# A change to a kernel

A Trainium2 kernel in Tile for eight cores. Each change is traced through the code before it is run; then its result is given, and at the end why.

## The kernel

This version passes the check below. Lines that stand in the diff are not repeated here, as marked.

~~~python
# ... lines 1 to 11 stand in the diff
NB = 4
E = 7
# ... lines 14 to 19 stand in the diff
    t = pool.tile([128, n], F32, name=f"rs_t{tag}")
    nc.vector.tensor_scalar(out=v[:], in0=var, scalar1=1e-5, scalar2=None, op0=ALU.add)
    nc.vector.tensor_scalar(
        out=y[:].bitcast(I32), in0=v[:].bitcast(I32), scalar1=1, scalar2=None, op0=ALU.logical_shift_right
    )
    nc.vector.tensor_scalar(
        out=y[:].bitcast(I32), in0=y[:].bitcast(I32), scalar1=-1.0, scalar2=float(0x5F3759DF), op0=ALU.mult, op1=ALU.add
# ... lines 27 to 69 stand in the diff
            nc.sync.dma_start(out=t[:], in_=ap.rearrange("(k p) n -> p k n", p=128))
            W[key] = t
# ... lines 72 to 285 stand in the diff
                if rank:
                    phys = logical_to_physical_core_id(base, arm.node_id_4)
# ... lines 288 to 302 stand in the diff
~~~

## The check

Each version is built for the chip and then run in the instruction-level simulator with its race detector on. The run must end, and the outputs must be finite and agree with the reference within bounds. A version can fail by a data race, a semaphore race, a deadlock, NaN or inf, wrong values, a read of memory that it has not written, or a refusal by the build. The simulator fills memory that was never written with NaN and refuses most reads of bytes that still belong to an earlier tile. Tile gives a tile its slot at its first write; tiles of one tag take their slots in the order in which the code first writes them, while other ready work may be reordered; a deadlock over slots is found when the kernel is built.

## Change 1, to the kernel above

~~~diff
--- before.py
+++ after.py
@@ -1,11 +1,14 @@
+from contextlib import ExitStack
 import concourse.bass as bass
 import concourse.tile as tile
-from concourse import mybir
+from concourse import dve_ops, mybir
 from concourse.libnrt import PhysicalAddress, logical_to_physical_core_id
 from concourse.replica_groups import get_dma_mask_from_physical
 F32 = mybir.dt.float32
 BF16 = mybir.dt.bfloat16
 I32 = mybir.dt.int32
+U32 = mybir.dt.uint32
+U16 = mybir.dt.uint16
 ACTF = mybir.ActivationFunctionType
 ALU = mybir.AluOpType
 AX = mybir.AxisListType
@@ -14,6 +17,7 @@
 def input_shard_spec():
     ax = ("core_a", "core_b", "hbm")
     return {"x": (ax, None, None), "ctx_512": (ax, None, None)}
+KLIM = 200.0
 def rsqrt(nc, pool, var, n, tag):
     v = pool.tile([128, n], F32, name=f"rs_v{tag}")
     y = pool.tile([128, n], F32, name=f"rs_y{tag}")
@@ -27,43 +31,41 @@
     )
     for _ in range(3):
         nc.vector.tensor_tensor(out=t[:], in0=y[:], in1=y[:], op=ALU.mult)
-        nc.vector.tensor_tensor(out=t[:], in0=t[:], in1=v[:], op=ALU.mult)
-        nc.vector.tensor_scalar(out=t[:], in0=t[:], scalar1=-0.5, scalar2=1.5, op0=ALU.mult, op1=ALU.add)
-        nc.vector.tensor_tensor(out=y[:], in0=y[:], in1=t[:], op=ALU.mult)
+        nc.vector.scalar_tensor_tensor(out=t[:], in0=t[:], scalar=-0.5, in1=v[:], op0=ALU.mult, op1=ALU.mult)
+        nc.vector.scalar_tensor_tensor(out=y[:], in0=t[:], scalar=1.5, in1=y[:], op0=ALU.add, op1=ALU.mult)
     return y
 def kernel(tc: tile.TileContext, ins: dict, outs: list) -> None:
     nc = tc.nc
     x, ctx = ins["x"], ins["ctx_512"]
     out = outs[0]
-    from contextlib import ExitStack
     with ExitStack() as st:
         const = st.enter_context(tc.tile_pool(name="const", bufs=1))
         wpool = st.enter_context(tc.tile_pool(name="w", bufs=1))
+        small = st.enter_context(tc.tile_pool(name="small", bufs=2))
+        psp = st.enter_context(tc.tile_pool(name="psp", bufs=1, space=bass.MemoryType.PSUM))
         work = st.enter_context(tc.tile_pool(name="work", bufs=2))
-        xs, cs = [], []
+        def pt(shape, dt, name):
+            return psp.tile(shape, dt, name=name, tag="pt", bufs=2)
+        def pbig(shape, name):
+            return psp.tile(shape, F32, name=name, tag="big", bufs=2)
+        def pacc(name):
+            return psp.tile([128, 2, 512], F32, name=name, tag="acc", bufs=1)
+        call = const.tile([128, NB, 128], BF16, name="call")
+        nc.sync.dma_start(out=call[:], in_=ctx[:, :, :].rearrange("b t d -> t b d"))
+        xs = []
         for b in range(NB):
             xt = const.tile([128, 512], BF16, name=f"x{b}")
-            nc.sync.dma_start(out=xt[:], in_=x[b])
+            (nc.scalar if b % 2 == 0 else nc.sync).dma_start(out=xt[:], in_=x[b])
             xs.append(xt)
-            ct = const.tile([128, 128], BF16, name=f"c{b}")
-            nc.scalar.dma_start(out=ct[:], in_=ctx[b])
-            cs.append(ct)
+        wr = const.tile([128, 4, 8], BF16, name="wr")
+        nc.gpsimd.memset(wr[:], 0.0)
+        nc.scalar.dma_start(out=wr[:, :, 0:E], in_=ins["L0_ffn_Wr"][:, :].rearrange("(k p) e -> p k e", p=128))
         gts = const.tile([128, 2], BF16, name="gts")
-        nc.scalar.dma_start(out=gts[:, 0:1], in_=ins["g_xattn"][:].partition_broadcast(128))
-        nc.scalar.dma_start(out=gts[:, 1:2], in_=ins["g_ffn"][:].partition_broadcast(128))
-        rb = const.tile([128, 2, E], BF16, name="rb")
-        nc.scalar.dma_start(out=rb[:, 0, :], in_=ins["L0_ffn_br"][:].partition_broadcast(128))
-        nc.scalar.dma_start(out=rb[:, 1, :], in_=ins["L0_ffn_gate_bias"][:].partition_broadcast(128))
-        wr = const.tile([128, 4, E], BF16, name="wr")
-        nc.scalar.dma_start(out=wr[:], in_=ins["L0_ffn_Wr"][:, :].rearrange("(k p) e -> p k e", p=128))
-        bst = const.tile([64, 128], BF16, name="bst")
-        nc.scalar.dma_start(out=bst[0:28, :], in_=ins["L0_ffn_bup"][:, :].rearrange("e (k p) -> (e k) p", p=128))
-        nc.scalar.dma_start(out=bst[28:32, :], in_=ins["L0_ffn_bsu"][:].rearrange("(k p) -> k p", p=128))
-        nc.scalar.dma_start(out=bst[32:60, :], in_=ins["L0_ffn_bgate"][:, :].rearrange("e (k p) -> (e k) p", p=128))
-        nc.scalar.dma_start(out=bst[60:64, :], in_=ins["L0_ffn_bsg"][:].rearrange("(k p) -> k p", p=128))
-        bdn = const.tile([8, 512], BF16, name="bdn")
-        nc.scalar.dma_start(out=bdn[0:7, :], in_=ins["L0_ffn_bdown"][:, :])
-        nc.scalar.dma_start(out=bdn[7:8, :], in_=ins["L0_ffn_bsd"][:].rearrange("(o h) -> o h", o=1))
+        nc.gpsimd.dma_start(out=gts[:, 0:1], in_=ins["g_xattn"][:].partition_broadcast(128))
+        nc.gpsimd.dma_start(out=gts[:, 1:2], in_=ins["g_ffn"][:].partition_broadcast(128))
+        rbb = const.tile([128, 2, E], BF16, name="rbb")
+        nc.gpsimd.dma_start(out=rbb[:, 0, :], in_=ins["L0_ffn_br"][:].partition_broadcast(128))
+        nc.gpsimd.dma_start(out=rbb[:, 1, :], in_=ins["L0_ffn_gate_bias"][:].partition_broadcast(128))
         W = {}
         def load_w(key, ap):
             t = wpool.tile([128, 4, 512], BF16, name=f"w_{key[0]}_{key[1]}")
@@ -72,214 +74,380 @@
         load_w(("u", 7), ins["L0_ffn_Wsu"][:, :])
         load_w(("g", 7), ins["L0_ffn_Wsg"][:, :])
         load_w(("d", 7), ins["L0_ffn_Wsd"][:, :])
+        bst = const.tile([64, 128], BF16, name="bst")
+        nc.gpsimd.dma_start(out=bst[0:28, :], in_=ins["L0_ffn_bup"][:, :].rearrange("e (k p) -> (e k) p", p=128))
+        nc.gpsimd.dma_start(out=bst[28:32, :], in_=ins["L0_ffn_bsu"][:].rearrange("(k p) -> k p", p=128))
+        nc.gpsimd.dma_start(out=bst[32:60, :], in_=ins["L0_ffn_bgate"][:, :].rearrange("e (k p) -> (e k) p", p=128))
+        nc.gpsimd.dma_start(out=bst[60:64, :], in_=ins["L0_ffn_bsg"][:].rearrange("(k p) -> k p", p=128))
+        bdn = const.tile([16, 512], BF16, name="bdn")
+        nc.gpsimd.memset(bdn[:], 0.0)
+        nc.gpsimd.dma_start(out=bdn[0:7, :], in_=ins["L0_ffn_bdown"][:, :])
+        nc.gpsimd.dma_start(out=bdn[7:8, :], in_=ins["L0_ffn_bsd"][:].rearrange("(o h) -> o h", o=1))
         for e in range(E):
             load_w(("u", e), ins["L0_ffn_Wup"][e])
             load_w(("g", e), ins["L0_ffn_Wgate"][e])
             load_w(("d", e), ins["L0_ffn_Wdown"][e])
+        def iota(shape, pattern, cm, name, dt=F32, base=0):
+            t = const.tile(shape, dt, name=name)
+            nc.gpsimd.iota(t[:], pattern=pattern, base=base, channel_multiplier=cm, allow_small_or_imprecise_dtypes=True)
+            return t
+        onesb = const.tile([128, 256], BF16, name="onesb")
+        nc.vector.memset(onesb[:], 1.0)
+        ident = const.tile([128, 128], BF16, name="ident")
+        nc.gpsimd.affine_select(
+            out=ident[:], in_=onesb[:, 0:128], pattern=[[-1, 128]], compare_op=ALU.is_equal, fill=0.0, base=0,
+            channel_multiplier=1)
         xnp, cp, vvs = [], [], []
-        for i in range(2):
-            t = const.tile([128, 2, 4, 4, 32], BF16, name=f"xnp{i}")
-            nc.gpsimd.memset(t[:], 0.0)
+        for b in range(NB):
+            t = const.tile([128, 8, 32], BF16, name=f"cp{b}")
+            nc.gpsimd.memset(t[:], 1.0)
+            nc.gpsimd.tensor_copy(t[:, :, 0:16], call[:, b, :].rearrange("p (k d) -> p k d", d=16))
+            cp.append(t)
+            t = const.tile([128, 8, 17], BF16, name=f"vv{b}")
+            nc.gpsimd.memset(t[:], 1.0)
+            nc.gpsimd.tensor_copy(t[:, :, 0:16], call[:, b, :].rearrange("p (k d) -> p k d", d=16))
+            vvs.append(t)
+            t = const.tile([128, 2, 4, 4, 32], BF16, name=f"xnp{b}")
+            nc.vector.memset(t[:], 0.0)
             xnp.append(t)
-            t = const.tile([128, 8, 32], BF16, name=f"cp{i}")
-            nc.gpsimd.memset(t[:], 0.0)
-            cp.append(t)
-            t = const.tile([128, 8, 17], BF16, name=f"vv{i}")
-            nc.gpsimd.memset(t[:], 1.0)
-            vvs.append(t)
-        idf = const.tile([128, 128], F32, name="idf")
-        ident = const.tile([128, 128], BF16, name="ident")
-        nc.gpsimd.memset(idf[:], 1.0)
+        ksq = const.tile([128, NB * 128], F32, name="ksq")
+        cflat = call[:].rearrange("p b d -> p (b d)")
+        nc.gpsimd.tensor_tensor(out=ksq[:], in0=cflat, in1=cflat, op=ALU.mult)
+        kn = const.tile([128, 32], F32, name="kn")
+        nc.vector.tensor_reduce(out=kn[:], in_=ksq[:].rearrange("p (k d) -> p k d", d=16), axis=AX.X, op=ALU.add)
+        kok = const.tile([128, 32], BF16, name="kok")
+        nc.vector.tensor_scalar(out=kok[:], in0=kn[:], scalar1=KLIM, scalar2=None, op0=ALU.is_le)
+        pf = pt([128, 32], F32, "pf")
+        nc.tensor.matmul(pf[:], lhsT=onesb[:, 0:128], rhs=kok[:], start=True, stop=True)
+        kmin = const.tile([128, 1], F32, name="kmin")
+        nc.vector.tensor_reduce(out=kmin[:], in_=pf[:], axis=AX.X, op=ALU.min)
+        kflag = const.tile([128, 1], I32, name="kflag")
+        nc.vector.tensor_scalar(out=kflag[:], in0=kmin[:], scalar1=127.5, scalar2=None, op0=ALU.is_lt)
+        ub = const.tile([128, 128], BF16, name="ub")
         nc.gpsimd.affine_select(
-            out=idf[:], in_=idf[:], pattern=[[-1, 128]], compare_op=ALU.is_equal, fill=0.0, base=0, channel_multiplier=1
-        )
-        nc.vector.tensor_copy(ident[:], idf[:])
+            out=ub[:], in_=onesb[:, 0:128], pattern=[[1, 128]], compare_op=ALU.is_gt, fill=0.0, base=0,
+            channel_multiplier=-1)
+        nc.vector.scalar_tensor_tensor(
+            out=ub[:], in0=ident[:], scalar=-1024.0, in1=ub[:], op0=ALU.mult, op1=ALU.add)
+        iota8 = iota([128, 8], [[1, 8]], 0, "iota8")
+        iota256 = iota([128, 256], [[1, 256]], 0, "iota256")
+        slot = iota([128, 2], [[128, 2]], 1, "slot")
+        sel = const.tile([16, E, 128], BF16, name="sel")
+        nc.gpsimd.memset(sel[:], 1.0)
+        nc.gpsimd.affine_select(
+            out=sel[:], in_=sel[:], pattern=[[-1, E], [0, 128]], compare_op=ALU.is_equal, fill=0.0, base=-8,
+            channel_multiplier=1)
+        rb = const.tile([128, 2, 8], F32, name="rb")
+        nc.vector.memset(rb[:], -1.0e30)
+        nc.vector.tensor_copy(rb[:, :, 0:E], rbb[:])
         tg = const.tile([128, 2], F32, name="tg")
         nc.scalar.activation(tg[:], gts[:], ACTF.Tanh)
-        nc.vector.tensor_scalar(out=tg[:, 1:2], in0=tg[:, 1:2], scalar1=0.5, scalar2=None, op0=ALU.mult)
-        bdn2 = const.tile([8, 512], BF16, name="bdn2")
-        nc.vector.tensor_scalar(out=bdn2[:], in0=bdn[:], scalar1=2.0, scalar2=None, op0=ALU.mult)
-        iota8 = const.tile([128, 8], F32, name="iota8")
-        nc.gpsimd.iota(iota8[:], pattern=[[1, 8]], base=0, channel_multiplier=0, allow_small_or_imprecise_dtypes=True)
         bT = const.tile([128, 64], F32, name="bT")
-        bTh = const.tile([128, 64], F32, name="bTh")
-        x1 = [const.tile([128, 512], F32, name=f"x1_{b}") for b in range(NB)]
-        xn2T = const.tile([128, 4, NB, 128], BF16, name="xn2T")
-        wts = [const.tile([128, 8], F32, name=f"wts{b}") for b in range(NB)]
-        wtT = const.tile([8, NB, 128], BF16, name="wtT")
-        with ExitStack() as ps1:
-            ps_s = ps1.enter_context(tc.tile_pool(name="ps_s", bufs=2, space=bass.MemoryType.PSUM))
-            ps_t = ps1.enter_context(tc.tile_pool(name="ps_t", bufs=2, space=bass.MemoryType.PSUM))
-            ps_o = ps1.enter_context(tc.tile_pool(name="ps_o", bufs=1, space=bass.MemoryType.PSUM))
-            pb = ps_t.tile([128, 64], BF16, name="pb", tag="pt")
-            nc.tensor.transpose(pb[:], bst[:], ident[0:64, 0:64])
-            nc.vector.tensor_copy(bT[:], pb[:])
-            nc.vector.tensor_scalar(out=bTh[:], in0=pb[:], scalar1=0.5, scalar2=None, op0=ALU.mult)
-            mv = const.tile([128, NB, 2], F32, name="mv")
+        pb = pt([128, 64], BF16, "pb")
+        nc.tensor.transpose(pb[:], bst[:], ident[0:64, 0:64])
+        nc.vector.tensor_copy(bT[:], pb[:])
+        ggs = []
+        for i in range(3):
+            t = const.tile([128, 4, 256], BF16, name=f"gg{i}")
+            nc.gpsimd.memset(t[:], 0.0)
+            ggs.append(t)
+        x1s = [const.tile([128, 2, 512], F32, name=f"x1_{g}") for g in range(2)]
+        xns = [const.tile([128, 2, 512], BF16, name=f"xn_{g}") for g in range(2)]
+        xTs = [const.tile([128, 4, 256], BF16, name=f"xT{g}") for g in range(2)]
+        posm = [const.tile([128, 2, 8], F32, name=f"posm{g}") for g in range(2)]
+        wpb = [const.tile([128, 2, 16], BF16, name=f"wpb{g}") for g in range(2)]
+        wpT = [const.tile([16, 2, 128], BF16, name=f"wpT{g}") for g in range(2)]
+        cnts = [const.tile([128, 2, 8], I32, name=f"cnt{g}") for g in range(2)]
+        mv = const.tile([128, NB, 2], F32, name="mv")
+        for b in range(NB):
+            bs = small.tile([128, 6], F32, name="bs")
+            nc.vector.bn_stats(bs[:], xs[b][:])
+            nc.vector.bn_aggr(mv[:, b, :], bs[:])
+        rstd = rsqrt(nc, const, mv[:, :, 1], NB, "a")
+        for b in range(NB):
+            for s in range(2):
+                nc.vector.tensor_scalar(
+                    out=xnp[b][:, s, :, :, 0:16].rearrange("p g k d -> p k g d"),
+                    in0=xs[b][:, s * 256 : s * 256 + 256].rearrange("p (k g d) -> p k g d", g=4, d=16),
+                    scalar1=mv[:, b, 0:1], scalar2=rstd[:, b : b + 1], op0=ALU.subtract, op1=ALU.mult,
+                )
+        def qk_transposes(b):
+            kT = work.tile([128, 2, 128], BF16, name="kT")
+            qT = work.tile([128, 2, 4, 128], BF16, name="qT")
+            pk = pt([128, 2, 128], BF16, "pk")
+            for s in range(2):
+                nc.tensor.transpose(pk[:, s, :], cp[b][:, s * 4 : s * 4 + 4, :].rearrange("p k d -> p (k d)"), ident[:])
+            nc.vector.tensor_copy(kT[:], pk[:])
+            pq = pt([128, 2, 4, 128], BF16, "pq")
+            for s in range(2):
+                for g in range(4):
+                    nc.tensor.transpose(pq[:, s, g, :], xnp[b][:, s, g].rearrange("p k d -> p (k d)"), ident[:])
+            nc.vector.tensor_copy(qT[:], pq[:])
+            return kT, qT
+        flag = nc.values_load(kflag[0:1, 0:1], min_val=0, max_val=1)
+        with tc.If(flag > 0):
             for b in range(NB):
-                bs = work.tile([128, 6], F32, name="bs")
-                nc.vector.bn_stats(bs[:], xs[b][:])
-                nc.vector.bn_aggr(mv[:, b, :], bs[:])
-            rstd = rsqrt(nc, const, mv[:, :, 1], NB, "a")
-            for b in range(NB):
-                xn, cx, vv = xnp[b % 2], cp[b % 2], vvs[b % 2]
+                kT, qT = qk_transposes(b)
                 for s in range(2):
-                    nc.vector.tensor_scalar(
-                        out=xn[:, s, :, :, 0:16].rearrange("p g k d -> p k g d"),
-                        in0=xs[b][:, s * 256 : s * 256 + 256].rearrange("p (k g d) -> p k g d", g=4, d=16),
-                        scalar1=mv[:, b, 0:1], scalar2=rstd[:, b : b + 1], op0=ALU.subtract, op1=ALU.mult,
-                    )
-                nc.gpsimd.tensor_copy(cx[:, :, 0:16], cs[b][:].rearrange("p (k d) -> p k d", d=16))
-                nc.gpsimd.tensor_copy(vv[:, :, 0:16], cs[b][:].rearrange("p (k d) -> p k d", d=16))
-                kT = work.tile([128, 2, 128], BF16, name="kT")
-                qT = work.tile([128, 2, 4, 128], BF16, name="qT")
-                pk = ps_t.tile([128, 2, 128], BF16, name="pk", tag="pt")
-                for s in range(2):
-                    nc.tensor.transpose(pk[:, s, :], cx[:, s * 4 : s * 4 + 4, :].rearrange("p k d -> p (k d)"), ident[:])
-                nc.vector.tensor_copy(kT[:], pk[:])
-                pq = ps_t.tile([128, 2, 4, 128], BF16, name="pq", tag="pt")
-                for s in range(2):
-                    for g in range(4):
-                        nc.tensor.transpose(pq[:, s, g, :], xn[:, s, g].rearrange("p k d -> p (k d)"), ident[:])
-                    nc.vector.tensor_copy(qT[:, s], pq[:, s])
-                P = work.tile([128, 8, 4, 128], BF16, name="P")
-                for s in range(2):
-                    for jp in range(2):
-                        sc = ps_s.tile([128, 2, 512], F32, name="sc")
-                        for jj in range(2):
-                            j = jp * 2 + jj
-                            nc.tensor.matmul(
-                                sc[:, jj, :], lhsT=kT[32 * j : 32 * j + 16, s, :],
-                                rhs=qT[32 * j : 32 * j + 16, s].rearrange("p g t -> p (g t)"), start=True, stop=True,
-                            )
-                        k0 = s * 4 + jp * 2
-                        nc.scalar.activation(
-                            P[:, k0 : k0 + 2].rearrange("p a g t -> p a (g t)"), sc[:], ACTF.Exp, scale=0.25
-                        )
-                ao = work.tile([128, 512], F32, name="ao")
-                rec = work.tile([128, 32], F32, name="rec")
-                for hf in range(2):
-                    po = ps_o.tile([128, 16, 17], F32, name="po")
-                    for kk in range(4):
+                    mneg = small.tile([128, 4, 4], F32, name="mneg")
+                    for j in range(4):
+                        ps = pt([128, 4, 128], F32, "ps")
                         for g in range(4):
                             nc.tensor.matmul(
-                                po[:, kk * 4 + g, :], lhsT=P[:, hf * 4 + kk, g, :], rhs=vv[:, hf * 4 + kk, :],
-                                start=True, stop=True,
-                            )
-                    r = rec[:, hf * 16 : hf * 16 + 16]
-                    nc.vector.reciprocal(r, po[:, :, 16])
-                    nc.vector.tensor_scalar(out=r, in0=r, scalar1=tg[:, 0:1], scalar2=None, op0=ALU.mult)
-                    nc.vector.tensor_tensor(
-                        out=ao[:, hf * 256 : hf * 256 + 256].rearrange("p (h d) -> p h d", d=16),
-                        in0=po[:, :, 0:16], in1=r.unsqueeze(2).to_broadcast([128, 16, 16]), op=ALU.mult,
+                                ps[:, g, :], lhsT=qT[32 * j : 32 * j + 16, s, g, :], rhs=kT[32 * j : 32 * j + 16, s, :],
+                                start=True, stop=True)
+                        nc.vector.tensor_reduce(out=mneg[:, :, j], in_=ps[:], axis=AX.X, op=ALU.max)
+                    nc.vector.tensor_scalar(
+                        out=xnp[b][:, s, :, :, 16], in0=mneg[:], scalar1=-1.0, scalar2=None, op0=ALU.mult)
+        def attention(b):
+            kT, qT = qk_transposes(b)
+            P = work.tile([128, 8, 512], BF16, name="P")
+            for s in range(2):
+                for jp in range(2):
+                    sc = pbig([128, 2, 512], "sc")
+                    for jj in range(2):
+                        j = jp * 2 + jj
+                        nc.tensor.matmul(
+                            sc[:, jj, :], lhsT=kT[32 * j : 32 * j + 17, s, :],
+                            rhs=qT[32 * j : 32 * j + 17, s].rearrange("p g t -> p (g t)"), start=True, stop=True,
+                        )
+                    k0 = s * 4 + jp * 2
+                    nc.scalar.activation(P[:, k0 : k0 + 2, :], sc[:], ACTF.Exp, scale=0.25)
+            pa = pacc("po")
+            po = pa[:, :, 0:272].rearrange("p f (h d) -> p f h d", d=17)
+            for k in range(8):
+                for g in range(4):
+                    nc.tensor.matmul(
+                        po[:, k // 4, (k % 4) * 4 + g, :], lhsT=P[:, k, g * 128 : (g + 1) * 128],
+                        rhs=vvs[b][:, k, :], start=True, stop=True,
                     )
-                nc.vector.tensor_tensor(out=x1[b][:], in0=ao[:], in1=xs[b][:], op=ALU.add)
-                bs2 = work.tile([128, 6], F32, name="bs2")
-                mv2 = work.tile([128, 2], F32, name="mv2")
-                nc.vector.bn_stats(bs2[:], x1[b][:])
-                nc.vector.bn_aggr(mv2[:], bs2[:])
-                rs2 = rsqrt(nc, work, mv2[:, 1:2], 1, "b")
-                xn2 = work.tile([128, 512], BF16, name="xn2")
+            rec = small.tile([128, 2, 16], F32, name="rec")
+            nc.vector.reciprocal(rec[:], po[:, :, :, 16])
+            nc.vector.tensor_scalar(out=rec[:], in0=rec[:], scalar1=tg[:, 0:1], scalar2=None, op0=ALU.mult)
+            ao = work.tile([128, 512], F32, name="ao")
+            nc.vector.tensor_tensor(
+                out=ao[:].rearrange("p (f h d) -> p f h d", f=2, d=16),
+                in0=po[:, :, :, 0:16], in1=rec[:].unsqueeze(3).to_broadcast([128, 2, 16, 16]), op=ALU.mult,
+            )
+            nc.gpsimd.tensor_tensor(out=x1s[b // 2][:, b % 2, :], in0=ao[:], in1=xs[b][:], op=ALU.add)
+        def ln2_router(g):
+            x1, xT = x1s[g], xTs[g]
+            mv2 = small.tile([128, 2, 2], F32, name="mv2")
+            for t in range(2):
+                bs2 = small.tile([128, 6], F32, name="bs2")
+                nc.vector.bn_stats(bs2[:], x1[:, t, :])
+                nc.vector.bn_aggr(mv2[:, t, :], bs2[:])
+            rs2 = rsqrt(nc, small, mv2[:, :, 1], 2, "b")
+            pg = pt([128, 2, 8], F32, "pg")
+            for t in range(2):
+                xn2 = xns[g][:, t, :]
                 nc.vector.tensor_scalar(
-                    out=xn2[:], in0=x1[b][:], scalar1=mv2[:, 0:1], scalar2=rs2[:],
+                    out=xn2, in0=x1[:, t, :], scalar1=mv2[:, t, 0:1], scalar2=rs2[:, t : t + 1],
                     op0=ALU.subtract, op1=ALU.mult,
                 )
-                px = ps_t.tile([128, 4, 128], BF16, name="px", tag="pt")
+                px = pt([128, 4, 128], BF16, "px")
                 for k in range(4):
                     nc.tensor.transpose(px[:, k, :], xn2[:, k * 128 : (k + 1) * 128], ident[:])
-                nc.vector.tensor_copy(xn2T[:, :, b, :], px[:])
-                pg = ps_t.tile([128, E], F32, name="pg", tag="pt")
+                nc.vector.tensor_copy(xT[:, :, t * 128 : (t + 1) * 128], px[:])
+            for t in range(2):
                 for k in range(4):
-                    nc.tensor.matmul(pg[:], lhsT=xn2T[:, k, b, :], rhs=wr[:, k, :], start=(k == 0), stop=(k == 3))
-                gate = work.tile([128, 8], F32, name="gate")
-                bg = work.tile([128, 8], F32, name="bg")
-                nc.vector.memset(gate[:, 7:8], -3.0e38)
-                nc.vector.memset(bg[:, 7:8], -3.0e38)
-                nc.vector.tensor_tensor(out=gate[:, 0:7], in0=pg[:], in1=rb[:, 0, :], op=ALU.add)
-                nc.vector.tensor_tensor(out=bg[:, 0:7], in0=gate[:, 0:7], in1=rb[:, 1, :], op=ALU.add)
-                mx = work.tile([128, 8], F32, name="mx")
-                mi = work.tile([128, 8], mybir.dt.uint32, name="mi")
-                nc.vector.max_with_indices(mx[:], mi[:], bg[:])
-                mif = work.tile([128, 2], F32, name="mif")
-                nc.vector.tensor_copy(mif[:], mi[:, 0:2])
-                oh = work.tile([128, 2, 8], F32, name="oh")
-                gs = work.tile([128, 2], F32, name="gs")
-                junk = work.tile([128, 2, 8], F32, name="junk")
-                for i in range(2):
-                    nc.vector.tensor_scalar(
-                        out=oh[:, i, :], in0=iota8[:], scalar1=mif[:, i : i + 1], scalar2=None, op0=ALU.is_equal
+                    nc.tensor.matmul(
+                        pg[:, t, :], lhsT=xT[:, k, t * 128 : (t + 1) * 128], rhs=wr[:, k, :],
+                        start=(k == 0), stop=(k == 3),
                     )
-                    nc.vector.tensor_tensor(out=junk[:, i, :], in0=oh[:, i, :], in1=gate[:], op=ALU.mult)
-                nc.vector.tensor_reduce(out=gs[:], in_=junk[:], axis=AX.X, op=ALU.add)
-                d = work.tile([128, 2], F32, name="d")
+            gate = small.tile([128, 2, 8], F32, name="gate")
+            bg = small.tile([128, 2, 8], F32, name="bg")
+            nc.vector.tensor_tensor(
+                out=gate[:], in0=pg[:], in1=rb[:, 0:1, :].to_broadcast([128, 2, 8]), op=ALU.add)
+            nc.vector.tensor_tensor(
+                out=bg[:], in0=gate[:], in1=rb[:, 1:2, :].to_broadcast([128, 2, 8]), op=ALU.add)
+            mx = small.tile([128, 2, 8], F32, name="mx")
+            mi = small.tile([128, 2, 8], U32, name="mi")
+            for t in range(2):
+                nc.vector.max_with_indices(mx[:, t, :], mi[:, t, :], bg[:, t, :])
+            mif = small.tile([128, 2, 2], F32, name="mif")
+            nc.vector.tensor_copy(mif[:], mi[:, :, 0:2])
+            oh = small.tile([128, 2, 2, 8], F32, name="oh")
+            nc.vector.tensor_tensor(
+                out=oh[:].rearrange("p t i e -> p (t i) e"), in0=iota8[:].unsqueeze(1).to_broadcast([128, 4, 8]),
+                in1=mif[:].rearrange("p t i -> p (t i)").unsqueeze(2).to_broadcast([128, 4, 8]), op=ALU.is_equal,
+            )
+            M = small.tile([128, 2, 8], BF16, name="M")
+            nc.vector.tensor_tensor(out=M[:], in0=oh[:, :, 0, :], in1=oh[:, :, 1, :], op=ALU.add)
+            pp = pt([128, 3, 8], F32, "pp")
+            nc.tensor.matmul(pp[:, 2, :], lhsT=onesb[:, 0:128], rhs=M[:, 0, :], start=True, stop=False)
+            nc.tensor.matmul(pp[:, 2, :], lhsT=onesb[:, 0:128], rhs=M[:, 1, :], start=False, stop=True)
+            nc.tensor.matmul(pp[:, 0, :], lhsT=ub[:], rhs=M[:, 0, :], start=True, stop=True)
+            nc.tensor.matmul(pp[:, 1, :], lhsT=ub[:], rhs=M[:, 1, :], start=True, stop=False)
+            nc.tensor.matmul(pp[:, 1, :], lhsT=onesb[:, 0:128], rhs=M[:, 0, :], start=False, stop=True)
+            big = small.tile([128, 8], F32, name="bigc")
+            nc.vector.tensor_scalar(out=cnts[g][:, 0, :], in0=pp[:, 2, :], scalar1=1.0, scalar2=None, op0=ALU.max)
+            nc.vector.tensor_scalar(
+                out=big[:], in0=pp[:, 2, :], scalar1=128.5, scalar2=511.0, op0=ALU.is_gt, op1=ALU.mult)
+            nc.vector.tensor_scalar(out=cnts[g][:, 1, :], in0=big[:], scalar1=1.0, scalar2=None, op0=ALU.add)
+            nc.vector.tensor_scalar(out=posm[g][:], in0=pp[:, 0:2, :], scalar1=1024.0, scalar2=None, op0=ALU.add)
+            nc.vector.tensor_copy(wpb[g][:, :, 8:16], posm[g][:])
+            Mh = small.tile([128, 2, 8], F32, name="Mh")
+            nc.vector.tensor_scalar(out=Mh[:], in0=M[:], scalar1=0.5, scalar2=None, op0=ALU.mult)
+            mg = small.tile([128, 2, 8], F32, name="mg")
+            nc.vector.tensor_tensor(out=mg[:], in0=Mh[:], in1=gate[:], op=ALU.mult)
+            gs = small.tile([128, 2], F32, name="gs")
+            nc.vector.tensor_reduce(out=gs[:], in_=mg[:], axis=AX.X, op=ALU.add)
+            z = small.tile([128, 2, 8], F32, name="z")
+            nc.vector.tensor_tensor(
+                out=z[:], in0=gate[:], in1=gs[:].unsqueeze(2).to_broadcast([128, 2, 8]), op=ALU.subtract)
+            nc.scalar.activation(z[:], z[:], ACTF.Tanh)
+            nc.vector.scalar_tensor_tensor(
+                out=wpb[g][:, :, 0:8], in0=z[:], scalar=1.0, in1=Mh[:], op0=ALU.add, op1=ALU.mult)
+            nc.vector.memset(wpb[g][:, :, 7:8], 1.0)
+            pw = pt([16, 2, 128], BF16, "pw")
+            for t in range(2):
+                nc.tensor.transpose(pw[:, t, :], wpb[g][:, t, :], ident[:])
+            nc.vector.tensor_copy(wpT[g][:], pw[:])
+        regs = {}
+        def load_regs(g):
+            for e in range(E):
+                c = cnts[g]
+                n = nc.tensor.value_load(c[0:1, 0, e : e + 1], min_val=1, max_val=256)
+                n2 = nc.tensor.value_load(c[0:1, 1, e : e + 1], min_val=1, max_val=512)
+                r, r2 = nc.tensor.shape_register(g * 14 + 2 * e), nc.tensor.shape_register(g * 14 + 2 * e + 1)
+                nc.tensor.move_shape([r, r2], [[(1, n)], [(1, n2)]])
+                regs["pe", g, e], regs["pe2", g, e] = r, r2
+                n = nc.scalar.value_load(c[0:1, 0, e : e + 1], min_val=1, max_val=256)
+                r = nc.scalar.shape_register(g * 7 + e)
+                nc.scalar.move_shape([r], [[(1, n)]])
+                regs["act", g, e] = r
+                n = nc.vector.value_load(c[0:1, 0, e : e + 1], min_val=1, max_val=256)
+                n2 = nc.vector.value_load(c[0:1, 1, e : e + 1], min_val=1, max_val=512)
+                if g == 0:
+                    regs["rv", e] = [nc.vector.shape_register(3 * e + k) for k in range(3)]
+                r = regs["rv", e]
+                nc.vector.move_shape(r, [[(1, n), (256, 4)], [(1, n2)], [(1, n)]])
+                regs["dve", g, e], regs["dve2", g, e], regs["dve1", g, e] = r
+        def dyn(ap, key, g, e):
+            return ap if e == 7 else ap.shape_from_register(regs[key, g, e])
+        state = {}
+        def stage_d(i, g, e):
+            s = state[i] = {}
+            if e == 7:
+                s["x"] = xTs[g]
+                return
+            S = work.tile([128, 2, 256], BF16, name="S", bufs=3)
+            for t in range(2):
+                nc.gpsimd.tensor_scalar(
+                    out=S[:, t, :], in0=iota256[:], scalar1=posm[g][:, t, e : e + 1], scalar2=None, op0=ALU.is_equal)
+            ps = pt([128, 512], F32, "pst")
+            nc.tensor.matmul(
+                ps[:, 0:256], lhsT=sel[:, e, :], rhs=wpT[g][:].rearrange("p t c -> p (t c)"), start=True, stop=True)
+            for c in range(2):
+                for t in range(2):
+                    nc.tensor.matmul(
+                        ps[:, 256 + c : 257 + c], lhsT=S[:, t, c * 128 : (c + 1) * 128], rhs=wpb[g][:, t, e : e + 1],
+                        start=(t == 0), stop=(t == 1))
+            ST = work.tile([128, 2, 256], BF16, name="ST", bufs=4)
+            for c in range(2):
                 nc.vector.tensor_scalar(
-                    out=d[:, 0:1], in0=gs[:, 0:1], scalar1=gs[:, 1:2], scalar2=0.5, op0=ALU.subtract, op1=ALU.mult
-                )
-                nc.vector.tensor_scalar(out=d[:, 1:2], in0=d[:, 0:1], scalar1=-1.0, scalar2=None, op0=ALU.mult)
-                nc.scalar.activation(d[:], d[:], ACTF.Tanh)
-                nc.vector.tensor_scalar(out=d[:], in0=d[:], scalar1=0.5, scalar2=0.5, op0=ALU.mult, op1=ALU.add)
-                w0 = work.tile([128, 8], F32, name="w0")
-                nc.vector.tensor_scalar(out=w0[:], in0=oh[:, 0, :], scalar1=d[:, 0:1], scalar2=None, op0=ALU.mult)
-                nc.vector.scalar_tensor_tensor(
-                    out=wts[b][:], in0=oh[:, 1, :], scalar=d[:, 1:2], in1=w0[:], op0=ALU.mult, op1=ALU.add
-                )
-                nc.vector.memset(wts[b][:, 7:8], 1.0)
-                wb = work.tile([128, 8], BF16, name="wb")
-                nc.vector.tensor_copy(wb[:], wts[b][:])
-                nc.vector.tensor_scalar(out=wts[b][:], in0=wts[b][:], scalar1=tg[:, 1:2], scalar2=None, op0=ALU.mult)
-                pw = ps_t.tile([8, 128], BF16, name="pw", tag="pt")
-                nc.tensor.transpose(pw[:], wb[:], ident[:])
-                nc.vector.tensor_copy(wtT[:, b, :], pw[:])
-        res = const.tile([128, NB, 512], BF16, name="res")
-        with ExitStack() as ps2:
-            ps_u = ps2.enter_context(tc.tile_pool(name="ps_u", bufs=2, space=bass.MemoryType.PSUM))
-            ps_g = ps2.enter_context(tc.tile_pool(name="ps_g", bufs=2, space=bass.MemoryType.PSUM))
-            ps_d = ps2.enter_context(tc.tile_pool(name="ps_d", bufs=2, space=bass.MemoryType.PSUM))
-            for e in [7, 0, 1, 2, 3, 4, 5, 6]:
-                u = work.tile([128, 4, 512], BF16, name="u")
-                g = work.tile([128, 4, 512], BF16, name="g")
-                for m in range(4):
-                    pu = ps_u.tile([128, 512], F32, name="pu")
+                    out=ST[:, c, :], in0=ps[:, 0:256], scalar1=slot[:, c : c + 1], scalar2=None, op0=ALU.is_equal)
+            pr = small.tile([128, 2], F32, name="pr", bufs=4)
+            nc.vector.tensor_copy(pr[:], ps[:, 256:258])
+            px = pbig([128, 4, 256], "pxg")
+            for m in range(4):
+                for t in range(2):
+                    nc.tensor.matmul(
+                        dyn(px[:, m, :], "pe", g, e), lhsT=xns[g][:, t, m * 128 : (m + 1) * 128],
+                        rhs=dyn(S[:, t, :], "pe", g, e), start=(t == 0), stop=(t == 1))
+            xg = work.tile([128, 4, 256], BF16, name="xg")
+            nc.vector.tensor_copy(dyn(xg[:], "dve", g, e), dyn(px[:], "dve", g, e))
+            s["x"], s["ST"], s["pr"] = xg, ST, pr
+        def ffn_up(i, g, e, kind, src):
+            p = pbig([128, 4, 256], "p" + kind)
+            for m in range(4):
+                for k in range(4):
+                    nc.tensor.matmul(
+                        dyn(p[:, m, :], "pe", g, e), lhsT=W[kind, e][:, k, m * 128 : (m + 1) * 128],
+                        rhs=dyn(src[:, k, :], "pe", g, e), start=(k == 0), stop=(k == 3))
+            return p
+        def stage_u(i, g, e):
+            s = state[i]
+            p = ffn_up(i, g, e, "u", s["x"])
+            s["u"] = work.tile([128, 4, 256], BF16, name="u")
+            for m in range(4):
+                nc.vector.tensor_scalar(
+                    out=dyn(s["u"][:, m, :], "dve1", g, e), in0=dyn(p[:, m, :], "dve1", g, e),
+                    scalar1=bT[:, e * 4 + m : e * 4 + m + 1], scalar2=None, op0=ALU.add)
+        def stage_g(i, g, e):
+            s = state[i]
+            p = ffn_up(i, g, e, "g", s["u"])
+            sg = work.tile([128, 4, 256], BF16, name="sg")
+            for m in range(4):
+                nc.scalar.activation(
+                    dyn(sg[:, m, :], "act", g, e), dyn(p[:, m, :], "act", g, e), ACTF.Silu,
+                    bias=bT[:, 32 + e * 4 + m : 33 + e * 4 + m])
+            s["gg"] = gg = ggs[i % 3]
+            if e == 7:
+                nc.vector.tensor_tensor(out=gg[:], in0=sg[:], in1=s["u"][:], op=ALU.mult)
+            else:
+                nc.vector.custom_op(
+                    dve_ops.TENSOR_TENSOR_REDUCE, out=dyn(gg[:], "dve", g, e), in0=dyn(sg[:], "dve", g, e),
+                    in1=dyn(s["u"][:], "dve", g, e), s0=0.0, s1=1.0)
+        def first(g):
+            if g in accs:
+                return False
+            accs[g] = pacc(f"acc{g}")
+            return True
+        accs = {}
+        def stage_dn(i, g, e):
+            s = state[i]
+            gg = s["gg"]
+            if e == 7:
+                st0 = first(g)
+                for t in range(2):
                     for k in range(4):
                         nc.tensor.matmul(
-                            pu[:], lhsT=W["u", e][:, k, m * 128 : (m + 1) * 128],
-                            rhs=xn2T[:, k].rearrange("p b t -> p (b t)"), start=(k == 0), stop=(k == 3),
-                        )
-                    nc.scalar.activation(u[:, m, :], pu[:], ACTF.Identity, bias=bT[:, e * 4 + m : e * 4 + m + 1])
-                for m in range(4):
-                    pgt = ps_g.tile([128, 512], F32, name="pgt")
-                    for k in range(4):
-                        nc.tensor.matmul(
-                            pgt[:], lhsT=W["g", e][:, k, m * 128 : (m + 1) * 128], rhs=u[:, k, :],
-                            start=(k == 0), stop=(k == 3),
-                        )
-                    c = 32 + e * 4 + m
-                    th = work.tile([128, 512], BF16, name="th")
-                    nc.scalar.activation(th[:], pgt[:], ACTF.Tanh, scale=0.5, bias=bTh[:, c : c + 1])
-                    a = work.tile([128, 512], BF16, name="a")
-                    nc.vector.scalar_tensor_tensor(
-                        out=a[:], in0=pgt[:], scalar=bT[:, c : c + 1], in1=u[:, m, :], op0=ALU.add, op1=ALU.mult
-                    )
-                    nc.vector.scalar_tensor_tensor(
-                        out=g[:, m, :], in0=th[:], scalar=1.0, in1=a[:], op0=ALU.add, op1=ALU.mult
-                    )
-                for b in range(NB):
-                    pd = ps_d.tile([128, 512], F32, name="pd")
-                    for k in range(4):
-                        nc.tensor.matmul(
-                            pd[:], lhsT=g[:, k, b * 128 : (b + 1) * 128], rhs=W["d", e][:, k, :],
-                            start=(k == 0), stop=(k == 3 and e != 7),
-                        )
-                    if e == 7:
-                        nc.tensor.matmul(pd[:], lhsT=wtT[:, b, :], rhs=bdn2[:], start=False, stop=True)
-                    nc.vector.scalar_tensor_tensor(
-                        out=res[:, b, :] if e == 6 else x1[b][:], in0=pd[:], scalar=wts[b][:, e : e + 1], in1=x1[b][:],
-                        op0=ALU.mult, op1=ALU.add,
-                    )
-        every = const.tile([128, 7, NB, 512], BF16, name="every")
-        o4 = out[:, :, :].rearrange("(r b) t h -> r t b h", b=NB)
-        with tc.collective(replica_groups=[list(range(8))], shared_outs=[every[:]], sems=1) as cc:
-            (recv,) = cc.sems
+                            accs[g][:, t, :], lhsT=gg[:, k, t * 128 : (t + 1) * 128], rhs=W["d", 7][:, k, :],
+                            start=st0 and k == 0, stop=False)
+                    nc.tensor.matmul(accs[g][:, t, :], lhsT=wpT[g][:, t, :], rhs=bdn[:], start=False, stop=False)
+                return
+            y = work.tile([128, 2, 512], BF16, name="y", bufs=3)
+            for c in range(2):
+                py = pt([128, 512], F32, "py")
+                for k in range(4):
+                    o, w = py[:], W["d", e][:, k, :]
+                    if c:
+                        o, w = o.shape_from_register(regs["pe2", g, e]), w.shape_from_register(regs["pe2", g, e])
+                    nc.tensor.matmul(
+                        o, lhsT=gg[:, k, c * 128 : (c + 1) * 128], rhs=w, start=(k == 0), stop=(k == 3))
+                if c == 0:
+                    nc.scalar.mul(y[:, 0, :], py[:], s["pr"][:, 0:1])
+                else:
+                    r = regs["dve2", g, e]
+                    nc.vector.tensor_scalar(
+                        out=y[:, 1, :].shape_from_register(r), in0=py[:].shape_from_register(r),
+                        scalar1=s["pr"][:, 1:2], scalar2=None, op0=ALU.mult)
+            s["y"] = y
+        def stage_c(i, g, e, last):
+            s = state[i]
+            if e == 7:
+                return
+            st0 = first(g)
+            for c in range(2):
+                for t in range(2):
+                    o, w = accs[g][:, t, :], s["y"][:, c, :]
+                    if c:
+                        o, w = o.shape_from_register(regs["pe2", g, e]), w.shape_from_register(regs["pe2", g, e])
+                    nc.tensor.matmul(
+                        o, lhsT=s["ST"][:, c, t * 128 : (t + 1) * 128], rhs=w, start=st0 and c == 0,
+                        stop=last and c == 1)
+        every = nc.dram_tensor("every", [2, 7, 128, 2, 512], BF16)
+        o4 = out[:, :, :].rearrange("(r g b) t h -> g r t b h", g=2, b=2)
+        def finish_group(g, cc):
+            res = work.tile([128, 2, 512], BF16, name="res")
+            for t in range(2):
+                nc.vector.scalar_tensor_tensor(
+                    out=res[:, t, :], in0=accs[g][:, t, :], scalar=tg[:, 1:2], in1=x1s[g][:, t, :],
+                    op0=ALU.mult, op1=ALU.add)
+            ev = every[g]
+            recv = cc.sems[g]
             for arm in tc.SwitchCoreId([mybir.EngineType.Pool], n=256):
                 rank = arm.logical % 8
                 base = arm.logical - rank
@@ -288,15 +456,43 @@
                     pa = PhysicalAddress.from_phys(phys, node_id=arm.node_id_4)
                     mask = get_dma_mask_from_physical(arm.pa.phys, phys)
                     cc.remote_dma(
-                        every[:, rank - 1], res[:], remote_sem=recv, pid=pa.pnc, routing_id=pa.rid, dma_engine_mask=mask
-                    )
+                        ev[rank - 1], res[:], remote_sem=recv, pid=pa.pnc, routing_id=pa.rid,
+                        dma_engine_mask=mask)
                 else:
-                    cc.wait_entry_barrier(synchronizes=[every[:]])
+                    if g == 0:
+                        cc.wait_entry_barrier(synchronizes=[every[:, :, :, :, :]])
                     n = 0
                     for r in range(1, 8):
                         sp = logical_to_physical_core_id(base + r, arm.node_id_4)
                         n += bin(get_dma_mask_from_physical(sp, arm.pa.phys)).count("1")
-                    nc.gpsimd.dma_start(out=o4[0], in_=res[:])
-                    cc.wait_inc(recv, n, acquire=[every[:]])
+                    nc.gpsimd.dma_start(out=o4[g, 0], in_=res[:])
+                    cc.wait_inc(recv, n, acquire=[ev])
                     for r in range(1, 8):
-                        nc.gpsimd.dma_start(out=o4[r], in_=every[:, r - 1])
+                        nc.gpsimd.dma_start(out=o4[g, r], in_=ev[r - 1])
+        attention(0)
+        attention(1)
+        ln2_router(0)
+        load_regs(0)
+        attention(2)
+        attention(3)
+        ln2_router(1)
+        load_regs(1)
+        jobs = [(0, 7)] + [(0, e) for e in range(E)] + [(1, 0), (1, 7)] + [(1, e) for e in range(1, E)]
+        N = len(jobs)
+        with tc.collective(replica_groups=[list(range(8))], shared_outs=[every[:, :, :, :, :]], sems=2) as cc:
+            for i in range(-2, N + 2):
+                if 0 <= i + 2 < N:
+                    stage_d(i + 2, *jobs[i + 2])
+                if 0 <= i + 1 < N:
+                    stage_u(i + 1, *jobs[i + 1])
+                if 0 <= i < N:
+                    stage_g(i, *jobs[i])
+                if 0 <= i - 1 < N:
+                    stage_dn(i - 1, *jobs[i - 1])
+                if 0 <= i - 2 < N:
+                    j = i - 2
+                    g, e = jobs[j]
+                    last = j + 1 == N or jobs[j + 1][0] != g
+                    stage_c(j, g, e, last)
+                    if last:
+                        finish_group(g, cc)
~~~

### Trace

1. The hunks, in order.
 - Imports `dve_ops`, U32/U16; adds `KLIM`; `rsqrt` fuses two steps into `scalar_tensor_tensor`.
 - Pools become `const`, `w`, `small` (2), `work` (2) and one PSUM pool `psp` with tags `pt`, `big`, `acc`.
 - Loads move between queues; `call`, `wr` (padded to 8), `rbb`, `bdn` (16 rows) are new shapes.
 - Setup: `cp`/`vvs`/`xnp` per b, a `kflag` test, `ub`, `sel`, `slot`, `ggs`.
 - An `If` writes column 16 of `xnp`; attention uses K=17.
 - `ln2_router` builds positions, counts and weights; `load_regs` fills shape registers on three engines.
 - FFN becomes gathered jobs in five stages over two groups; `every` is in DRAM, `sems=2`, `finish_group` per group.
 - The schedule at the end: `load_regs(0)`, `load_regs(1)`, then the job loop.

2. PSUM space. `pt`: among the largest are `pst` [128,512] F32 and `pq` 2*4*128*2 = 2048 B, one bank, bufs 2, so 2 banks. `big`: 2*512*4 = 4096 B, bufs 2, so 4 banks. `acc`: 4096 B, bufs 1, so 2 banks. The total is 8, which the Trainium skill's PSUM page gives per partition. It fits.

3. SBUF space. `w`: 24 tiles of 4096 B = 96 KiB. `const`: `xnp` 8, `x1s` 8, `ggs` 6, `xs` 4, `xns` 4, `xTs` 4 KiB and the rest about 13 KiB, near 47 KiB. `work`: `P` 16, `y` 6, `qT`, `ao`, `ST`, `xg`, `u`, `sg`, `res` 4 each, `S` 3, `kT` 1, so 54 KiB. With `small` near 2 KiB this is about 200 KiB against 208, more than 5 KiB away.

4. Can the single `acc` slot deadlock? Jobs: 0 = (0,7), 1..7 = (0,0)..(0,6), 8 = (1,0), 9 = (1,7), then up to (1,6). `stage_dn(0)` first writes acc0 after attention(3)'s `po` is read by `reciprocal` and the `ao` multiply. At i=9 `stage_c(7)` is last and `finish_group(0)` reads acc0. `stage_dn(8)` at i=9 touches only `py`. At i=10 `stage_dn(9)` calls `first(1)`, after acc0's last reader. The order is open; no cycle.

5. Accumulation flags. acc0: `start=st0 and k == 0` for t=0 and t=1, each its own bank, so each clears its own bits. The `bdn` matmul and `stage_c` follow with start=False. Group 1: job 9 starts before `stage_c(8)` at i=10, since `stage_dn` precedes `stage_c`. In `px` the m=0 and m=1 halves share a bank, but m=0 finishes before m=1 starts; the start clears bits, not data. These close.

6. Softmax column. `cp` columns 16..31 are 1, `xnp` column 16 is 0 unless the `If` writes `mneg * -1`. K=17 thus adds 0 or the negative maximum. `sc[:, jj, :]` gives different row tiles different banks, and the two `big` slots wait for the Exp that reads them, so no row-tile collision remains.

7. Router arithmetic. `ub` has 1 for j>p and -1024 on the diagonal; a chosen token gets pos-1024, plus 1024 gives pos ≤ 255, exact in bf16. Others get ≥ 1024 and match no slot. `sel` keeps p = 8+e, the row of `wpT` holding posm. `bdn` rows 8..15 are zeroed, so posm rows add nothing. The weight is (tanh(d/2)+1)*0.5, and column 7 is memset to 1. Values agree with the removed `wts` before its scaling by `tg`.

8. Counts and c=1. `cnts[:,0]` = max(count,1), `cnts[:,1]` = 512 if count > 128, else 1. With 1, `y[:,1,0:1]` is written and only that column is read. `gg` starts as zeros, so unused columns are finite. `pr` is zero in empty slots. This closes if each engine uses the count of its own group.

9. Do the engines hold that count? PE: `shape_register(g * 14 + 2 * e)`, 0..13 for g=0 and 14..27 for g=1. ScalarE: `g * 7 + e`, disjoint too. VectorE: `if g == 0: regs["rv", e] = [nc.vector.shape_register(3 * e + k) for k in range(3)]`, then `r = regs["rv", e]` for both groups, and `nc.vector.move_shape(r, ...)`. For e=0 registers 0,1,2 are written by g=0 and again by g=1; for e=6, 18,19,20 likewise. `regs["dve", 0, e]` and `regs["dve", 1, e]` name the same register.

10. When does the second write fall? `load_regs(0)` follows `ln2_router(0)`; `load_regs(1)` follows `ln2_router(1)`; the loop with `stage_d` comes after both. So in code order every VectorE use by group 0, such as `nc.vector.tensor_copy(dyn(xg[:], "dve", g, e), dyn(px[:], "dve", g, e))`, follows the g=1 move. No line reloads the register for group 0. VectorE therefore runs group 0 with group 1's counts, while PE and ScalarE use group 0's.

11. Hand run with job 1 = (0,0). Suppose counts 75 in group 0 and 70 in group 1. PE writes `px[:, m, 0:75]`; VectorE copies 70 columns to a fresh `xg`. `ffn_up` streams `xg[:, k, 0:75]` as rhs: columns 70..74 were never written. Suppose instead 70 and 75: PE writes `px[:, m, 0:70]` and VectorE reads 75. `px` sits in a `big` slot whose bytes 70..74 of each 256 belong to an earlier `sc` or `pu`/`pg` tile, not written under `px`. Either way the read covers bytes nobody wrote for that tile.

12. Might the counts be equal? There are 7 experts on each of 8 cores, with 256 tokens per group routed top-2. Equality for all 56 pairs is not credible; one unequal pair is enough. Middle job 4 = (0,3) behaves the same; the last group 0 job 7 = (0,6) too. Group 1 has its right counts. Where nothing stops the run, `gg` columns past VectorE's count would stay zero or stale, dropping tokens, so values would be wrong as well.

13. Remaining places. `finish_group` uses `recv = cc.sems[g]`, one per group, and separate halves `every[g]`, each read after `wait_inc`. The entry barrier appears in g=0 only, before either receive. GpSimd touches no PSUM: its `S` compares read `iota256` and `posm`, both SBUF. The internals of `custom_op` are not printed.

14. Weighing. The shared VectorE registers overwritten before the loop fail on every schedule that keeps code order, at the first gathered expert with unequal counts. The first symptom is expected to be a read of unwritten or earlier-tile bytes in `px`, `xg` or `u`; NaN on the way and wrong values are its later forms. No certain build refusal or deadlock was found earlier.

Verdict before the run: it reads memory that it has not written, or goes out of bounds (chance of passing: 8 in 100).

### Result

The version read memory that it had not written, or went out of bounds.

~~~text
concourse.bass_interp.WorkerFailure: Worker process crashed during simulation: 1 (exit code 1), 2 (exit code 1), 3 (exit code 1), 4 (exit code 1), 5 (exit code 1), 6 (exit code 1), 7 (exit code 1), 8 (exit code 1)
Worker 1 raised RuntimeError: Attempt to read data for psum tensor pxg_1890 (id: 82) accessed memory that's potentially conflicting with
- sc_1332 (line 50, id: 73)
(The other workers' errors are in this exception's `raised`, and on stderr.)
~~~

## Trying a fix

Steps 9 to 11 found it. The read past group 0's count in `pxg_1890`, where bytes of the earlier `sc_1332` remain, fits `regs["rv", e]` already holding group 1's counts. A repair must load each VectorE register immediately before its own group's job uses it.

~~~diff
--- before.py
+++ after.py
@@ -318,4 +318,6 @@
                 nc.scalar.move_shape([r], [[(1, n)]])
                 regs["act", g, e] = r
+        def load_dve(g, e):
+                c = cnts[g]
                 n = nc.vector.value_load(c[0:1, 0, e : e + 1], min_val=1, max_val=256)
                 n2 = nc.vector.value_load(c[0:1, 1, e : e + 1], min_val=1, max_val=512)
@@ -333,4 +335,5 @@
                 s["x"] = xTs[g]
                 return
+            load_dve(g, e)
             S = work.tile([128, 2, 256], BF16, name="S", bufs=3)
             for t in range(2):
~~~

Each `stage_d` now loads its expert's three VectorE registers. Group 0's last VectorE use for expert e comes at i=e+2; group 1 reloads at i=6 for e=0 and i=7+e otherwise, so both groups see their own counts. The 21 register numbers and all space totals stay. The risk is that the order between old uses and the reload is not kept by Tile, or that `custom_op` or a later stage hides a second fault. Chance of passing: 77 in 100.

The patched version stopped with an error in the simulator.

~~~text
concourse.bass_interp.WorkerFailure: Worker process crashed during simulation: 1 (exit code 1), 2 (exit code 1), 3 (exit code 1), 4 (exit code 1), 5 (exit code 1), 6 (exit code 1), 7 (exit code 1), 8 (exit code 1)
Worker 1 raised AssertionError: TENSOR_TENSOR_REDUCE: shape register 0 has more than the 1 free dims of its stream
(The other workers' errors are in this exception's `raised`, and on stderr.)
~~~

### A second try, on top of the first

The first fault is gone: the `pxg` read no longer fails, and an error that it hid now shows, in the custom operation of `stage_g`. The message says that shape register 0 has more than the 1 free dims of the stream. For group 0, e=0, `load_dve` gives registers 0, 1 and 2 the shapes `[(1, n), (256, 4)]`, `[(1, n2)]` and `[(1, n)]`, so "dve" is register 0 with two dims. `dyn(gg[:], "dve", g, e)`, and `sg` and `u` likewise, hand whole 4 by 256 tiles, likely folded into one contiguous dim. The change's `custom_op` call set it off. A repair needs a one-dim shape per stream: the existing "dve1" register over each `m`, as `stage_u` does. Changing "dve" itself would break the gather copy of `px`, which needs all four rows.

~~~diff
--- before.py
+++ after.py
@@ -391,7 +391,8 @@
                 nc.vector.tensor_tensor(out=gg[:], in0=sg[:], in1=s["u"][:], op=ALU.mult)
             else:
-                nc.vector.custom_op(
-                    dve_ops.TENSOR_TENSOR_REDUCE, out=dyn(gg[:], "dve", g, e), in0=dyn(sg[:], "dve", g, e),
-                    in1=dyn(s["u"][:], "dve", g, e), s0=0.0, s1=1.0)
+                for m in range(4):
+                    nc.vector.custom_op(
+                        dve_ops.TENSOR_TENSOR_REDUCE, out=dyn(gg[:, m, :], "dve1", g, e),
+                        in0=dyn(sg[:, m, :], "dve1", g, e), in1=dyn(s["u"][:, m, :], "dve1", g, e), s0=0.0, s1=1.0)
         def first(g):
             if g in accs:
~~~

Each call now names one row of up to 256 elements and a register with one dim, and the four calls together cover the columns that the single call meant to write. No new tile or register is added; there are only three more VectorE instructions per gathered job. The remaining risk is the unprinted arithmetic of `TENSOR_TENSOR_REDUCE` with `s0=0.0, s1=1.0`, and whatever the later stages hide, since none of them has completed in a run. Chance of passing: 72 in 100.

The patched version passed the check.

The run confirms both patches together, though not on a chip: group 0 runs with its own counts, and the product takes one row per call. Both faults are cured, and neither check is bypassed. The VectorE loads lose their place ahead of the loop, and one product instruction becomes four. The first try's "must load each VectorE register immediately before" is too strict: a reload anywhere between group 0's last use of the register and group 1's first would do. Registers indexed by group in `load_regs` would also separate the counts, if VectorE has the 42 that they need; its number of shape registers is not printed.

## Why change 1 failed

A shape register holds only its last move, so one set for both groups needs each use of group 0 to precede group 1's move. `load_regs(1)` stands before the job loop, and nothing in the change restores group 0's counts. By the code a chip would hold the same wrong counts. It would read stale PSUM where group 1's count is the larger, and leave zero or stale columns of `gg` for real tokens where it is the smaller, so those tokens would come out wrong: harm, not run.

The runs showed a second fault. A shape register may not carry more free dims than the stream that the operation makes of its operand. The gather copy ran with the two-dim shape, while `TENSOR_TENSOR_REDUCE` refused it, so acceptance by one operation does not carry over to another.

Before the change the kernel used no shape registers. Each engine worked on fixed widths, and the feed-forward product was made row by row with `scalar_tensor_tensor`, so neither rule applied.

The trace in hindsight. The forecast was right for the first fault, and steps 9 and 10 decided it. The second case of step 11 is the event in the first message, with invented counts. One detail of step 11 is false: in `px`, an F32 tile, 70..74 of each 256 are columns, not bytes. Step 12 guessed that counts differ, since the inputs are not printed; worker 1's message supports it for one core.

The trace did not find the second fault: step 13 left `custom_op` aside as unprinted, and step 14 foresaw only the register fault. The patched version's pass bears out the collective of step 13 as far as the check reaches. Step 1 counts `rbb` among the new shapes, but it keeps the shape of the old `rb`. The printed messages do not show the first case of step 11 or the dropped tokens of step 12: the only run with the shared counts in place stopped, and of its errors only worker 1's is printed.

To carry over. When shape registers are loaded for several groups before a loop uses them, check on each engine that the register index depends on the group, or move the load of each group after the last use by the group before it, as the patch does. Otherwise the last load sets the lengths for every group, and where the counts differ they no longer match the lengths used by the other engines. Check too, for each operation, that the register's shape has no more free dims than the operation's stream.
